# A change to a kernel

A Trainium2 kernel in Tile for eight cores. Each change is traced through the code before it is run; then its result is given, and at the end why.

## The inputs

From the reference program:

~~~python
kernel_name = 'mk_xattn_ffn_d1_seqx_r4_4e5ba6'
~~~

The reference program's inputs, by name, type and shape, before any split over the cores:

~~~text
x: bfloat16 [8, 112, 256]
ctx_768: bfloat16 [8, 375, 192]
L0_xattn_Wq: bfloat16 [256, 256]
L0_xattn_bq: bfloat16 [256]
L0_xattn_Wk: bfloat16 [192, 256]
L0_xattn_bk: bfloat16 [256]
L0_xattn_Wv: bfloat16 [192, 256]
L0_xattn_bv: bfloat16 [256]
L0_xattn_Wo: bfloat16 [256, 256]
L0_xattn_bo: bfloat16 [256]
L0_ffn_W_exp: bfloat16 [256, 1024]
L0_ffn_b_exp: bfloat16 [1024]
L0_ffn_up_weights: bfloat16 [10, 512, 2, 2]
L0_ffn_up_bias: bfloat16 [1024]
L0_ffn_down_weights: bfloat16 [10, 512, 2, 2]
L0_ffn_W_con: bfloat16 [1024, 256]
L0_ffn_b_con: bfloat16 [256]
L0_ffn_down_bias: bfloat16 [256]
~~~

## The kernel

This version passes the check below.

~~~python
import numpy as np
import ml_dtypes
import concourse.bass as bass
from concourse import mybir
BF = mybir.dt.bfloat16
F32 = mybir.dt.float32
I32 = mybir.dt.int32
ALU = mybir.AluOpType
ACTF = mybir.ActivationFunctionType
AX = mybir.AxisListType
T, D, S, CK, H, DH = 112, 256, 375, 192, 16, 16
KP, NCH = 125, 3
ALLC = ("core_a", "core_b", "hbm")
def input_shard_spec():
    return {
        "x": (ALLC, None, None),
        "ctx_768": (ALLC, None, None),
        "L0_ffn_W_exp": (None, ALLC),
        "L0_ffn_b_exp": (ALLC,),
        "L0_ffn_W_con": (None, ALLC),
    }
def _consts():
    c = np.zeros((128, 128 + 4 + 254), np.float32)
    c[:, :128] = np.eye(128)
    p = np.arange(128)
    for h in range(4):
        c[:, 128 + h] = (p % 64) // 16 == h
    off = 132
    for s in range(7):
        n = 2 ** (s + 1)
        c[:, off : off + n] = ((p >> s) & 1)[:, None]
        off += n
    return c.astype(ml_dtypes.bfloat16)
def kernel(tc, ins, outs):
    nc = tc.nc
    out = outs[0]
    V, A, G, PE, SP = nc.vector, nc.scalar, nc.gpsimd, nc.tensor, nc.sync
    ctab = nc.inline_tensor(_consts(), name="ctab")
    with (
        tc.sbuf_pool(name="sb", bufs=1) as sb,
        tc.psum_pool(name="ps", bufs=2) as psS,
        tc.psum_pool(name="po", bufs=1) as psO,
        tc.psum_pool(name="pm", bufs=2) as psM,
    ):
        def pm(shape, dt=F32):
            return psM.tile(shape, dt, name="pm")
        x_sb = sb.tile([T, D], BF, name="x_sb")
        ctx_sb = sb.tile([KP, NCH, CK], BF, name="ctx_sb")
        cst = sb.tile([128, 386], BF, name="cst")
        wq = sb.tile([128, 2, D], BF, name="wq")
        wk = sb.tile([96, 2, D], BF, name="wk")
        wv = sb.tile([96, 2, D], BF, name="wv")
        wo = sb.tile([128, 2, D], BF, name="wo")
        bqk = sb.tile([128, 3, 2], BF, name="bqk")
        rows = sb.tile([1, 3, D], BF, name="rows")
        wex = sb.tile([128, 2, 128], BF, name="wex")
        bex = sb.tile([128, 1], BF, name="bex")
        wco = sb.tile([128, 8, 32], BF, name="wco")
        upb = sb.tile([1, 1024], BF, name="upb")
        w789r = sb.tile([24, 512], BF, name="w789r")
        wt = sb.tile([128, 2, 508], BF, name="wt")
        SP.dma_start(out=x_sb[:], in_=ins["x"][0])
        A.dma_start(out=ctx_sb[:], in_=ins["ctx_768"][0].rearrange("(p c) d -> p c d", c=NCH))
        G.dma_start(out=cst[:], in_=ctab[:, :])
        SP.dma_start(out=wk[:], in_=ins["L0_xattn_Wk"].rearrange("(k p) n -> p k n", k=2))
        A.dma_start(out=wq[:], in_=ins["L0_xattn_Wq"].rearrange("(k p) n -> p k n", k=2))
        for i, n in enumerate(("bq", "bk", "bv")):
            SP.dma_start(out=bqk[:, i], in_=ins["L0_xattn_" + n].rearrange("(k p) -> p k", k=2))
        SP.dma_start(out=wv[:], in_=ins["L0_xattn_Wv"].rearrange("(k p) n -> p k n", k=2))
        pid = SP.partition_id()
        ws = (ins["L0_ffn_up_weights"], ins["L0_ffn_down_weights"])
        for m in (1, 0):
            SP.dma_start(out=w789r[12 * m : 12 * m + 12, :], in_=ws[m][7:10].rearrange("s (q p) a b -> (s q) (p a b)", q=4))
        SP.dma_start(out=wco[:], in_=ins["L0_ffn_W_con"].rearrange("(g p) c -> p g c", g=8))
        SP.dma_start(out=wex[:], in_=ins["L0_ffn_W_exp"].rearrange("(k p) n -> p k n", k=2))
        for s in range(6, -1, -1):
            for m in range(2):
                nb, rep, n = 64 >> s, 2 << s, 4 << s
                src = ws[m][s, bass.ds(pid * 64, 64)]
                src = bass.AP(src.tensor, src.offset, [[n, nb], [0, rep], [1, n]])
                d = wt[:, m, n - 4 : 2 * n - 4]
                SP.dma_start(out=d, in_=src)
        SP.dma_start(out=bex[:], in_=ins["L0_ffn_b_exp"].rearrange("(p o) -> p o", o=1))
        SP.dma_start(out=upb[:], in_=ins["L0_ffn_up_bias"].rearrange("(o n) -> o n", o=1))
        SP.dma_start(out=wo[:], in_=ins["L0_xattn_Wo"].rearrange("(k p) n -> p k n", k=2))
        for i, n in enumerate(("L0_xattn_bo", "L0_ffn_b_con", "L0_ffn_down_bias")):
            SP.dma_start(out=rows[:, i], in_=ins[n].rearrange("(o n) -> o n", o=1))
        ident = cst[:, 0:128]
        hmask = cst[:, 128:132]
        bmask = cst[:, 132:386]
        ones = sb.tile([1, 128], BF, name="ones")
        ohot = sb.tile([1, 33], BF, name="ohot")
        vaug = sb.tile([KP, NCH, H, 17], BF, name="vaug")
        G.memset(ones[:], 1.0)
        ones32 = sb.tile([33, 128], BF, name="ones32")
        G.memset(ones32[32:33, :], 1.0)
        G.memset(ohot[:], 0.0)
        G.memset(ohot[:, 32:33], 1.0)
        G.memset(vaug[:, :, :, 16:17], 1.0)
        a2a_s = sb.tile([128, 8, 65], BF, name="a2a_s")
        a2a_r = sb.tile([128, 8, 65], BF, name="a2a_r")
        u_s = sb.tile([33, 1024], BF, name="u_s")
        u_r = sb.tile([128, 2, 1024], BF, name="u_r")
        d_s = sb.tile([128, D], BF, name="d_s")
        d_r = sb.tile([128, 8, D], BF, name="d_r")
        y_s = sb.tile([T, D], BF, name="y_s")
        y_r = sb.tile([T, 8, D], BF, name="y_r")
        pt = pm([128, 4, 24], BF)
        for ab in range(4):
            PE.transpose(pt[:, ab], w789r[:].rearrange("r (p e) -> r p e", e=4)[:, :, ab], ident[:24, :24])
        w789 = sb.tile([128, 4, 24], F32, name="w789")
        V.tensor_copy(w789[:], pt[:])
        def mix(eng, m, st, X, Y, tmp, w):
            if st == 0:
                pat = "p (h l b) c -> p h l b c"
            elif st == 1:
                pat = "p (h b l) c -> p h l b c"
            else:
                pat = "p (b h l) c -> p h l b c"
            Xv = X.rearrange(pat, h=2, l=2)
            Yv = Y.rearrange(pat, h=2, l=2)
            Wq = w789[:, :, 12 * m + 4 * st : 12 * m + 4 * st + 4].rearrange("p e (h l) -> p e h l", h=2)
            for a in range(2):
                tv = tmp[:, :, 0:w].rearrange("p (h l b) c -> p h l b c", h=2, l=2)
                for b in range(2):
                    e = (2 * a + b) if m == 0 else (2 * b + a)
                    wv_ = Wq[:, e].unsqueeze(3).to_broadcast([128, 2, 2, w])
                    eng.tensor_tensor(out=tv[:, :, :, b], in0=Xv[:, :, :, b], in1=wv_, op=ALU.mult)
                eng.tensor_tensor(out=Yv[:, :, :, a], in0=tv[:, :, :, 0], in1=tv[:, :, :, 1], op=ALU.add)
        z1 = sb.tile([128, 8, 32], F32, name="z1")
        z2 = sb.tile([128, 8, 32], F32, name="z2")
        ztmp = sb.tile([128, 8, 32], F32, name="ztmp")
        mix(G, 1, 2, wco[:], z1[:], ztmp[:], 32)
        mix(G, 1, 1, z1[:], z2[:], ztmp[:], 32)
        mix(G, 1, 0, z2[:], a2a_s[:, :, 33:65], ztmp[:], 32)
        fsel = sb.tile([128, 2, 254], BF, name="fsel")
        wtv = wt[:].rearrange("p m (f b) -> p m f b", b=2)
        V.tensor_copy(fsel[:], wtv[:, :, :, 0])
        for m in range(2):
            V.copy_predicated(fsel[:, m], bmask.bitcast(mybir.dt.uint16), wtv[:, m, :, 1])
        ta = sb.tile([128, 2, 64], F32, name="ta")
        tb = sb.tile([128, 2, 64], F32, name="tb")
        mfull = sb.tile([128, 2, 128], BF, name="mfull")
        V.tensor_copy(ta[:, :, 0:2], fsel[:, :, 0:2])
        cur, nxt = ta, tb
        for s in range(1, 7):
            n = 1 << s
            f = fsel[:, :, 2 * n - 2 : 4 * n - 2].rearrange("p m (q a) -> p m a q", a=2)
            dst = mfull if s == 6 else nxt
            o = dst[:, :, 0 : 2 * n].rearrange("p m (a q) -> p m a q", a=2)
            i0 = cur[:, :, 0:n].unsqueeze(2).to_broadcast([128, 2, 2, n])
            V.tensor_tensor(out=o, in0=i0, in1=f, op=ALU.mult)
            cur, nxt = nxt, cur
        pw = pm([128, 2, 128], BF)
        for k in range(2):
            PE.transpose(pw[:, k], wex[:, k], ident)
        wexT = sb.tile([128, 257], BF, name="wexT")
        A.copy(wexT[:, 0:256].rearrange("p (k n) -> p k n", k=2), pw[:])
        G.tensor_copy(wexT[:, 256:257], bex[:])
        pg = pm([128, 257])
        PE.matmul(pg[:], mfull[:, 0], wexT[:], start=True, stop=True)
        V.tensor_copy(a2a_s[:, :, 0:32], pg[:, 0:256].rearrange("p (s n) -> p s n", s=8))
        V.tensor_copy(a2a_s[:, :, 32:33], pg[:, 256:257].unsqueeze(1).to_broadcast([128, 8, 1]))
        pmt = pm([128, 128], BF)
        PE.transpose(pmt[:], mfull[:, 1], ident)
        mdT = sb.tile([128, 128], BF, name="mdT")
        A.copy(mdT[:], pmt[:])
        cctx = tc.collective(
            replica_groups=[list(range(8))],
            shared_outs=[a2a_r[:], u_r[:], d_r[:], y_r[:]],
            sems=5,
        )
        with cctx as cc:
            n = cc.remote_dma_broadcast_einops(a2a_r[:], a2a_s[:], remote_sem=cc.sems[0], rearrange="R p S a -> S p R a")
            cc.wait_inc(cc.sems[0], n, acquire=[a2a_r[:]])
            y1 = sb.tile([128, 8, 33], F32, name="y1")
            y2 = sb.tile([128, 8, 33], F32, name="y2")
            y3 = sb.tile([128, 8, 33], BF, name="y3")
            ytmp = sb.tile([128, 8, 33], F32, name="ytmp")
            mix(V, 0, 0, a2a_r[:, :, 0:33], y1[:], ytmp[:], 33)
            mix(V, 0, 1, y1[:], y2[:], ytmp[:], 33)
            mix(V, 0, 2, y2[:], y3[:], ytmp[:], 33)
            for hh in range(2):
                pu = pm([33, 512])
                PE.matmul(pu[:], ohot[:], upb[:, 512 * hh : 512 * hh + 512], start=True, stop=False)
                for g in range(4):
                    PE.matmul(pu[:, 128 * g : 128 * g + 128], y3[:, 4 * hh + g], ident, start=False, stop=(g == 3))
                V.tensor_copy(u_s[:, 512 * hh : 512 * hh + 512], pu[:])
            pd = pm([128, 256])
            PE.matmul(pd[:], mdT[:], a2a_r[:, :, 33:65], start=True, stop=True)
            V.tensor_copy(d_s[:], pd[:])
            nu = 0
            for k in range(2):
                nu += cc.remote_dma_broadcast_einops(u_r[:, k], u_s[16 * k : 16 * k + 16, :], remote_sem=cc.sems[1 + 3 * k], repeat="R p f -> S (R p) f")
                cc.wait_inc(cc.sems[1 + 3 * k], 16, acquire=[u_r[:, k]])
            n = cc.remote_dma_broadcast_einops(d_r[:], d_s[:], remote_sem=cc.sems[2], repeat="R p f -> S p R f")
            cc.wait_inc(cc.sems[2], n, acquire=[d_r[:]])
            def rsqrt(var, y, name):
                xh = sb.tile([T, 1], F32, name=name + "xh")
                ib = sb.tile([T, 1], I32, name=name + "ib")
                tt = sb.tile([T, 1], F32, name=name + "tt")
                V.tensor_scalar(out=xh[:], in0=var, scalar1=1e-5, scalar2=0.5, op0=ALU.add, op1=ALU.mult)
                V.tensor_single_scalar(out=ib[:], in_=xh[:].bitcast(I32), scalar=1, op=ALU.logical_shift_right)
                V.tensor_scalar(out=y[:].bitcast(I32), in0=ib[:], scalar1=-1.0, scalar2=float(0x5F3759DF - 0x400000), op0=ALU.mult, op1=ALU.add)
                for _ in range(2):
                    V.scalar_tensor_tensor(out=tt[:], in0=y[:], scalar=y[:], in1=xh[:], op0=ALU.mult, op1=ALU.mult)
                    V.tensor_scalar(out=y[:], in0=tt[:], scalar1=-1.5, scalar2=y[:], op0=ALU.add, op1=ALU.mult)
            def lnorm(src, name, perm=False):
                st = sb.tile([T, 6], F32, name=name + "st")
                mv = sb.tile([T, 2], F32, name=name + "mv")
                rs = sb.tile([T, 1], F32, name=name + "rs")
                o = sb.tile([T, D], BF, name=name + "o")
                V.bn_stats(out=st[:], in_=src)
                V.bn_aggr(out=mv[:], in_=st[:])
                rsqrt(mv[:, 1:2], rs, name)
                ov, iv = o[:], src
                if perm:
                    ov = ov.rearrange("t (k r p) -> t r k p", k=2, r=8)
                    iv = iv.rearrange("t (r k p) -> t r k p", r=8, k=2)
                V.tensor_scalar(out=ov, in0=iv, scalar1=mv[:, 0:1], scalar2=rs[:], op0=ALU.subtract, op1=ALU.mult)
                return o
            pc = pm([96, 2, NCH, 128], BF)
            for c in range(NCH):
                for k in range(2):
                    PE.transpose(pc[:, k, c, 0:KP], ctx_sb[:, c, 96 * k : 96 * k + 96], ident[:KP, :KP])
            ctxT = sb.tile([96, 2, KP * NCH], BF, name="ctxT")
            A.copy(ctxT[:].rearrange("p k (c n) -> p k c n", c=NCH), pc[:, :, :, 0:KP])
            xn = lnorm(x_sb[:], "ln1")
            px = pm([128, 2, T], BF)
            for k in range(2):
                PE.transpose(px[:, k], xn[:, 128 * k : 128 * k + 128], ident[:T, :T])
            xnT = sb.tile([128, 2, T], BF, name="xnT")
            V.tensor_copy(xnT[:], px[:])
            kT = sb.tile([128, 2, KP * NCH], BF, name="kT")
            qb = sb.tile([128, 2, 4, T], BF, name="qb")
            bq32 = sb.tile([128, 3, 2], F32, name="bq32")
            G.tensor_copy(bq32[:], bqk[:])
            for g in range(2):
                pk = pm([128, KP * NCH])
                for k in range(2):
                    PE.matmul(pk[:], wk[:, k, 128 * g : 128 * g + 128], ctxT[:, k], start=(k == 0), stop=(k == 1))
                A.activation(kT[:, g], pk[:], ACTF.Identity, bias=bq32[:, 1, g : g + 1])
                pq = pm([128, T])
                for k in range(2):
                    PE.matmul(pq[:], wq[:, k, 128 * g : 128 * g + 128], xnT[:, k], start=(k == 0), stop=(k == 1))
                V.scalar_tensor_tensor(
                    out=qb[:, g],
                    in0=pq[:].unsqueeze(1).to_broadcast([128, 4, T]),
                    scalar=bq32[:, 0, g : g + 1],
                    in1=hmask.unsqueeze(2).to_broadcast([128, 4, T]),
                    op0=ALU.add,
                    op1=ALU.mult,
                )
            for c in range(NCH):
                pv = pm([KP, D])
                for k in range(2):
                    PE.matmul(pv[:], ctxT[:, k, KP * c : KP * c + KP], wv[:, k], start=(k == 0), stop=(k == 1))
                V.tensor_copy(vaug[:, c, :, 0:16], pv[:].rearrange("p (h d) -> p h d", h=H))
            attn = sb.tile([T, H, DH], BF, name="attn")
            rden = sb.tile([T, H], F32, name="rden")
            attnT = sb.tile([128, 2, T], BF, name="attnT")
            for g in range(2):
                po = psO.tile([T, 8, 17], F32, name="po")
                for c in range(NCH):
                    psc = psS.tile([KP, 2, 512], F32, name="psc")
                    for q in range(2):
                        PE.matmul(
                            psc[:, q, 0:448],
                            kT[64 * q : 64 * q + 64, g, KP * c : KP * c + KP],
                            qb[64 * q : 64 * q + 64, g],
                            start=True,
                            stop=True,
                        )
                    pexp = sb.tile([KP, 8, T], BF, name=f"pexp{g}{c}")
                    A.activation(pexp[:].rearrange("p (q h) t -> p q (h t)", q=2), psc[:, :, 0:448], ACTF.Exp, scale=0.25)
                    for h in range(8):
                        PE.matmul(po[:, h], pexp[:, h], vaug[:, c, 8 * g + h], start=(c == 0 and h == 0), stop=(c == 2 and h == 7))
                V.reciprocal(rden[:, 8 * g : 8 * g + 8], po[:, :, 16])
                V.tensor_tensor(
                    out=attn[:, 8 * g : 8 * g + 8],
                    in0=po[:, :, 0:16],
                    in1=rden[:, 8 * g : 8 * g + 8].unsqueeze(2).to_broadcast([T, 8, 16]),
                    op=ALU.mult,
                )
                pa = pm([128, T], BF)
                PE.transpose(pa[:], attn[:, 8 * g : 8 * g + 8].rearrange("p h d -> p (h d)"), ident[:T, :T])
                V.tensor_scalar(out=attnT[:, g], in0=pa[:], scalar1=bq32[:, 2, g : g + 1], scalar2=None, op0=ALU.add)
            px1 = pm([T, D])
            PE.matmul(px1[:], ones[:, 0:T], rows[:, 0], start=True, stop=False)
            for g in range(2):
                PE.matmul(px1[:], attnT[:, g], wo[:, g], start=False, stop=(g == 1))
            x1 = sb.tile([T, D], F32, name="x1")
            V.tensor_tensor(out=x1[:], in0=px1[:], in1=x_sb[:], op=ALU.add)
            xn2 = lnorm(x1[:], "ln2", perm=True)
            px2 = pm([128, 2, T], BF)
            for k in range(2):
                PE.transpose(px2[:, k], xn2[:, 128 * k : 128 * k + 128], ident[:T, :T])
            xn2T = sb.tile([128, 2, T], BF, name="xn2T")
            V.tensor_copy(xn2T[:], px2[:])
            gT = sb.tile([128, 8, T], BF, name="gT")
            for hh in range(2):
                ph = pm([128, 4, T])
                for g in range(4):
                    gg = 4 * hh + g
                    PE.matmul(ph[:, g], u_s[32:33, 128 * gg : 128 * gg + 128], ones32[32:33, 0:T], start=(g == 0), stop=False)
                    for k in range(2):
                        PE.matmul(ph[:, g], u_r[:, k, 128 * gg : 128 * gg + 128], xn2T[:, k], start=False, stop=(g == 3 and k == 1))
                A.activation(gT[:, 4 * hh : 4 * hh + 4], ph[:], ACTF.Gelu)
            py = pm([T, D])
            for i in (1, 2):
                PE.matmul(py[:], ones[:, 0:T], rows[:, i], start=(i == 1), stop=False)
            for g in range(8):
                PE.matmul(py[:], gT[:, g], d_r[:, g], start=False, stop=(g == 7))
            V.tensor_tensor(out=y_s[:], in0=py[:], in1=x1[:], op=ALU.add)
            n = cc.remote_dma_broadcast_einops(y_r[:], y_s[:], remote_sem=cc.sems[3], repeat="R p f -> S p R f")
            cc.wait_inc(cc.sems[3], n, acquire=[y_r[:]])
        SP.dma_start(out=out.rearrange("r p f -> p r f"), in_=y_r[:])
~~~

## The check

Each version is built for the chip and then run in the instruction-level simulator with its race detector on. The run must end, and the outputs must be finite and agree with the reference within bounds. A version can fail by a data race, a semaphore race, a deadlock, NaN or inf, wrong values, a read of memory that it has not written, or a refusal by the build. The simulator fills memory that was never written with NaN and refuses most reads of bytes that still belong to an earlier tile. Tile gives a tile its slot at its first write; tiles of one tag take their slots in the order in which the code first writes them, while other ready work may be reordered; a deadlock over slots is found when the kernel is built.

## Change 1, to the kernel above

~~~diff
--- before.py
+++ after.py
@@ -1,13 +1,11 @@
 import numpy as np
 import ml_dtypes
 import concourse.bass as bass
-from concourse import mybir
+from concourse import masks, mybir
 BF = mybir.dt.bfloat16
 F32 = mybir.dt.float32
-I32 = mybir.dt.int32
 ALU = mybir.AluOpType
 ACTF = mybir.ActivationFunctionType
-AX = mybir.AxisListType
 T, D, S, CK, H, DH = 112, 256, 375, 192, 16, 16
 KP, NCH = 125, 3
 ALLC = ("core_a", "core_b", "hbm")
@@ -17,301 +15,356 @@
         "ctx_768": (ALLC, None, None),
         "L0_ffn_W_exp": (None, ALLC),
         "L0_ffn_b_exp": (ALLC,),
-        "L0_ffn_W_con": (None, ALLC),
     }
-def _consts():
-    c = np.zeros((128, 128 + 4 + 254), np.float32)
-    c[:, :128] = np.eye(128)
-    p = np.arange(128)
-    for h in range(4):
-        c[:, 128 + h] = (p % 64) // 16 == h
-    off = 132
+def _block_consts():
+    c = np.zeros((128, 7 * 128 + 127), np.float32)
+    b, r = np.arange(128)[:, None] // 64, np.arange(128)[:, None] % 64
+    i = np.arange(128)[None, :]
     for s in range(7):
-        n = 2 ** (s + 1)
-        c[:, off : off + n] = ((p >> s) & 1)[:, None]
-        off += n
+        c[:, 128 * s : 128 * s + 128] = ((i >> (s + 1)) == (r >> s)) & (((i >> s) & 1) == b)
+        n = 1 << s
+        c[:, 896 + n - 1 : 896 + 2 * n - 1] = (r % n) == np.arange(n)[None, :]
     return c.astype(ml_dtypes.bfloat16)
+def _sel_consts():
+    c = np.zeros((8, 24, 4, 28), np.float32)
+    for core in range(8):
+        b0, b1, b2 = core & 1, (core >> 1) & 1, core >> 2
+        for m in range(2):
+            for g0 in range(2):
+                c[core, 12 * m + 2 * b2 + b1, 2 * g0 + b0, 14 * m + g0] = 1
+                for g1 in range(2):
+                    c[core, 12 * m + 4 + 2 * b2 + g0, 2 * g1 + b1, 14 * m + 2 + 2 * g1 + g0] = 1
+                    for g2 in range(2):
+                        c[core, 12 * m + 8 + 2 * g1 + g0, 2 * g2 + b2, 14 * m + 6 + 4 * g2 + 2 * g1 + g0] = 1
+    return c.reshape(8 * 24, 112).astype(ml_dtypes.bfloat16)
 def kernel(tc, ins, outs):
     nc = tc.nc
     out = outs[0]
     V, A, G, PE, SP = nc.vector, nc.scalar, nc.gpsimd, nc.tensor, nc.sync
-    ctab = nc.inline_tensor(_consts(), name="ctab")
+    ctab = nc.inline_tensor(_block_consts(), name="ctab")
+    stab = nc.inline_tensor(_sel_consts(), name="stab")
     with (
         tc.sbuf_pool(name="sb", bufs=1) as sb,
         tc.psum_pool(name="ps", bufs=2) as psS,
         tc.psum_pool(name="po", bufs=1) as psO,
         tc.psum_pool(name="pm", bufs=2) as psM,
+        tc.psum_pool(name="pf", bufs=1) as psF,
     ):
         def pm(shape, dt=F32):
             return psM.tile(shape, dt, name="pm")
-        x_sb = sb.tile([T, D], BF, name="x_sb")
-        ctx_sb = sb.tile([KP, NCH, CK], BF, name="ctx_sb")
-        cst = sb.tile([128, 386], BF, name="cst")
-        wq = sb.tile([128, 2, D], BF, name="wq")
-        wk = sb.tile([96, 2, D], BF, name="wk")
-        wv = sb.tile([96, 2, D], BF, name="wv")
-        wo = sb.tile([128, 2, D], BF, name="wo")
-        bqk = sb.tile([128, 3, 2], BF, name="bqk")
-        rows = sb.tile([1, 3, D], BF, name="rows")
-        wex = sb.tile([128, 2, 128], BF, name="wex")
-        bex = sb.tile([128, 1], BF, name="bex")
-        wco = sb.tile([128, 8, 32], BF, name="wco")
-        upb = sb.tile([1, 1024], BF, name="upb")
-        w789r = sb.tile([24, 512], BF, name="w789r")
-        wt = sb.tile([128, 2, 508], BF, name="wt")
-        SP.dma_start(out=x_sb[:], in_=ins["x"][0])
-        A.dma_start(out=ctx_sb[:], in_=ins["ctx_768"][0].rearrange("(p c) d -> p c d", c=NCH))
-        G.dma_start(out=cst[:], in_=ctab[:, :])
+        def pf(shape, dt=F32):
+            return psF.tile(shape, dt, name="pf")
+        def st(shape, dt, name):
+            return sb.tile(shape, dt, name=name)
+        x_sb = st([T, D], BF, "x_sb")
+        ctx_sb = st([KP, NCH, CK], BF, "ctx_sb")
+        cst = st([128, 1023], BF, "cst")
+        sel = st([24, 112], BF, "sel")
+        wq = st([128, 2, D], BF, "wq")
+        wk = st([96, 2, D], BF, "wk")
+        wv = st([96, 2, D], BF, "wv")
+        wo = st([128, 2, D], BF, "wo")
+        bqk = st([128, 3, 2], BF, "bqk")
+        rows = st([1, 3, D], BF, "rows")
+        wex = st([128, 2, 128], BF, "wex")
+        wexT = st([128, 257], BF, "wexT")
+        wco = st([128, 8, D], BF, "wco")
+        upb = st([1, 1024], BF, "upb")
+        w789r = st([24, 512], BF, "w789r")
+        wt = st([128, 2, 7, 4], BF, "wt")
+        ws = (ins["L0_ffn_up_weights"], ins["L0_ffn_down_weights"])
+        def col(i):
+            return ins[i].rearrange("(k p) -> p k", k=2)
+        SP.dma_start(out=ctx_sb[:], in_=ins["ctx_768"][0].rearrange("(p c) d -> p c d", c=NCH))
+        A.dma_start(out=x_sb[:], in_=ins["x"][0])
         SP.dma_start(out=wk[:], in_=ins["L0_xattn_Wk"].rearrange("(k p) n -> p k n", k=2))
         A.dma_start(out=wq[:], in_=ins["L0_xattn_Wq"].rearrange("(k p) n -> p k n", k=2))
-        for i, n in enumerate(("bq", "bk", "bv")):
-            SP.dma_start(out=bqk[:, i], in_=ins["L0_xattn_" + n].rearrange("(k p) -> p k", k=2))
+        SP.dma_start(out=bqk[:, 1], in_=col("L0_xattn_bk"))
+        SP.dma_start(out=bqk[:, 0], in_=col("L0_xattn_bq"))
         SP.dma_start(out=wv[:], in_=ins["L0_xattn_Wv"].rearrange("(k p) n -> p k n", k=2))
+        SP.dma_start(out=cst[:], in_=ctab[:, :])
         pid = SP.partition_id()
-        ws = (ins["L0_ffn_up_weights"], ins["L0_ffn_down_weights"])
-        for m in (1, 0):
+        for m in range(2):
+            src = ws[m][0:7, bass.ds(pid * 64, 64)]
+            for b in range(2):
+                SP.dma_start(out=wt[64 * b : 64 * b + 64, m], in_=src.rearrange("s r a b -> r s (a b)"))
+        SP.dma_start(out=sel[:], in_=stab[bass.ds(pid * 24, 24), :])
+        for m in range(2):
             SP.dma_start(out=w789r[12 * m : 12 * m + 12, :], in_=ws[m][7:10].rearrange("s (q p) a b -> (s q) (p a b)", q=4))
+        SP.dma_start(out=wex[:], in_=ins["L0_ffn_W_exp"].rearrange("(k p) n -> p k n", k=2))
+        SP.dma_start(out=wexT[:, 256:257], in_=ins["L0_ffn_b_exp"].rearrange("(p o) -> p o", o=1))
+        SP.dma_start(out=bqk[:, 2], in_=col("L0_xattn_bv"))
         SP.dma_start(out=wco[:], in_=ins["L0_ffn_W_con"].rearrange("(g p) c -> p g c", g=8))
-        SP.dma_start(out=wex[:], in_=ins["L0_ffn_W_exp"].rearrange("(k p) n -> p k n", k=2))
-        for s in range(6, -1, -1):
-            for m in range(2):
-                nb, rep, n = 64 >> s, 2 << s, 4 << s
-                src = ws[m][s, bass.ds(pid * 64, 64)]
-                src = bass.AP(src.tensor, src.offset, [[n, nb], [0, rep], [1, n]])
-                d = wt[:, m, n - 4 : 2 * n - 4]
-                SP.dma_start(out=d, in_=src)
-        SP.dma_start(out=bex[:], in_=ins["L0_ffn_b_exp"].rearrange("(p o) -> p o", o=1))
+        SP.dma_start(out=wo[:], in_=ins["L0_xattn_Wo"].rearrange("(k p) n -> p k n", k=2))
         SP.dma_start(out=upb[:], in_=ins["L0_ffn_up_bias"].rearrange("(o n) -> o n", o=1))
-        SP.dma_start(out=wo[:], in_=ins["L0_xattn_Wo"].rearrange("(k p) n -> p k n", k=2))
         for i, n in enumerate(("L0_xattn_bo", "L0_ffn_b_con", "L0_ffn_down_bias")):
             SP.dma_start(out=rows[:, i], in_=ins[n].rearrange("(o n) -> o n", o=1))
-        ident = cst[:, 0:128]
-        hmask = cst[:, 128:132]
-        bmask = cst[:, 132:386]
-        ones = sb.tile([1, 128], BF, name="ones")
-        ohot = sb.tile([1, 33], BF, name="ohot")
-        vaug = sb.tile([KP, NCH, H, 17], BF, name="vaug")
+        idt = st([128, 128], BF, "idt")
+        hmask = st([128, 4], BF, "hmask")
+        ones = st([8, 128], BF, "ones")
+        vaug = st([KP, NCH, H, 17], BF, "vaug")
+        epst = st([T, 1], F32, "epst")
+        warm = st([128, 512], BF, "warm")
+        V.memset(warm[:], 0.0)
+        V.memset(epst[:], 1e-5)
+        masks.make_identity(nc, idt[:])
+        ident = idt[:]
+        V.tensor_reduce(out=hmask[:], in_=idt[:].rearrange("p (s h e) -> p h s e", s=2, h=4), axis=mybir.AxisListType.XY, op=ALU.max)
         G.memset(ones[:], 1.0)
-        ones32 = sb.tile([33, 128], BF, name="ones32")
-        G.memset(ones32[32:33, :], 1.0)
-        G.memset(ohot[:], 0.0)
-        G.memset(ohot[:, 32:33], 1.0)
         G.memset(vaug[:, :, :, 16:17], 1.0)
-        a2a_s = sb.tile([128, 8, 65], BF, name="a2a_s")
-        a2a_r = sb.tile([128, 8, 65], BF, name="a2a_r")
-        u_s = sb.tile([33, 1024], BF, name="u_s")
-        u_r = sb.tile([128, 2, 1024], BF, name="u_r")
-        d_s = sb.tile([128, D], BF, name="d_s")
-        d_r = sb.tile([128, 8, D], BF, name="d_r")
-        y_s = sb.tile([T, D], BF, name="y_s")
-        y_r = sb.tile([T, 8, D], BF, name="y_r")
-        pt = pm([128, 4, 24], BF)
-        for ab in range(4):
-            PE.transpose(pt[:, ab], w789r[:].rearrange("r (p e) -> r p e", e=4)[:, :, ab], ident[:24, :24])
-        w789 = sb.tile([128, 4, 24], F32, name="w789")
-        V.tensor_copy(w789[:], pt[:])
-        def mix(eng, m, st, X, Y, tmp, w):
-            if st == 0:
-                pat = "p (h l b) c -> p h l b c"
-            elif st == 1:
-                pat = "p (h b l) c -> p h l b c"
-            else:
-                pat = "p (b h l) c -> p h l b c"
-            Xv = X.rearrange(pat, h=2, l=2)
-            Yv = Y.rearrange(pat, h=2, l=2)
-            Wq = w789[:, :, 12 * m + 4 * st : 12 * m + 4 * st + 4].rearrange("p e (h l) -> p e h l", h=2)
-            for a in range(2):
-                tv = tmp[:, :, 0:w].rearrange("p (h l b) c -> p h l b c", h=2, l=2)
-                for b in range(2):
-                    e = (2 * a + b) if m == 0 else (2 * b + a)
-                    wv_ = Wq[:, e].unsqueeze(3).to_broadcast([128, 2, 2, w])
-                    eng.tensor_tensor(out=tv[:, :, :, b], in0=Xv[:, :, :, b], in1=wv_, op=ALU.mult)
-                eng.tensor_tensor(out=Yv[:, :, :, a], in0=tv[:, :, :, 0], in1=tv[:, :, :, 1], op=ALU.add)
-        z1 = sb.tile([128, 8, 32], F32, name="z1")
-        z2 = sb.tile([128, 8, 32], F32, name="z2")
-        ztmp = sb.tile([128, 8, 32], F32, name="ztmp")
-        mix(G, 1, 2, wco[:], z1[:], ztmp[:], 32)
-        mix(G, 1, 1, z1[:], z2[:], ztmp[:], 32)
-        mix(G, 1, 0, z2[:], a2a_s[:, :, 33:65], ztmp[:], 32)
-        fsel = sb.tile([128, 2, 254], BF, name="fsel")
-        wtv = wt[:].rearrange("p m (f b) -> p m f b", b=2)
-        V.tensor_copy(fsel[:], wtv[:, :, :, 0])
-        for m in range(2):
-            V.copy_predicated(fsel[:, m], bmask.bitcast(mybir.dt.uint16), wtv[:, m, :, 1])
-        ta = sb.tile([128, 2, 64], F32, name="ta")
-        tb = sb.tile([128, 2, 64], F32, name="tb")
-        mfull = sb.tile([128, 2, 128], BF, name="mfull")
-        V.tensor_copy(ta[:, :, 0:2], fsel[:, :, 0:2])
-        cur, nxt = ta, tb
-        for s in range(1, 7):
-            n = 1 << s
-            f = fsel[:, :, 2 * n - 2 : 4 * n - 2].rearrange("p m (q a) -> p m a q", a=2)
-            dst = mfull if s == 6 else nxt
-            o = dst[:, :, 0 : 2 * n].rearrange("p m (a q) -> p m a q", a=2)
-            i0 = cur[:, :, 0:n].unsqueeze(2).to_broadcast([128, 2, 2, n])
-            V.tensor_tensor(out=o, in0=i0, in1=f, op=ALU.mult)
-            cur, nxt = nxt, cur
-        pw = pm([128, 2, 128], BF)
+        for _ in range(5):
+            pw0 = psS.tile([128, 2, 512], F32, name="psc")
+            PE.matmul(pw0[:, 0], warm[:, 0:128], warm[:], start=True, stop=True)
+        u_p = st([128, 2, 1024], BF, "u_p")
+        a_r = st([128, 8, 2, 128], BF, "a_r")
+        u_s = st([128, 2, 128], BF, "u_s")
+        u_r = st([128, 2, 8, 128], BF, "u_r")
+        b_s = st([1, 1024], BF, "b_s")
+        b_r = st([8, 1024], BF, "b_r")
+        d_s = st([128, D], BF, "d_s")
+        d_r = st([128, 8, D], BF, "d_r")
+        y_s = st([T, D], BF, "y_s")
+        y_r = st([T, 8, D], BF, "y_r")
+        def lnorm(src, name):
+            sta = st([T, 6], F32, name + "st")
+            mv = st([T, 2], F32, name + "mv")
+            ln = st([T, 1], F32, name + "ln")
+            rs = st([T, 1], F32, name + "rs")
+            o = st([T, D], BF, name + "o")
+            V.bn_stats(out=sta[:], in_=src)
+            V.bn_aggr(out=mv[:], in_=sta[:])
+            A.activation(ln[:], mv[:, 1:2], ACTF.Ln, bias=epst[:])
+            A.activation(rs[:], ln[:], ACTF.Exp, scale=-0.5)
+            V.tensor_scalar(out=o[:], in0=src, scalar1=mv[:, 0:1], scalar2=rs[:], op0=ALU.subtract, op1=ALU.mult)
+            return o
+        pc = pm([96, 2, NCH, 128], BF)
+        for c in range(NCH):
+            for k in range(2):
+                PE.transpose(pc[:, k, c, 0:KP], ctx_sb[:, c, 96 * k : 96 * k + 96], ident[:KP, :KP])
+        ctxT = st([96, 2, KP * NCH], BF, "ctxT")
+        ctv = ctxT[:].rearrange("p k (c n) -> p k c n", c=NCH)
+        A.copy(ctv[:, 0], pc[:, 0, :, 0:KP])
+        V.tensor_copy(ctv[:, 1], pc[:, 1, :, 0:KP])
+        xn = lnorm(x_sb[:], "ln1")
+        px = pm([128, 2, T], BF)
         for k in range(2):
-            PE.transpose(pw[:, k], wex[:, k], ident)
-        wexT = sb.tile([128, 257], BF, name="wexT")
-        A.copy(wexT[:, 0:256].rearrange("p (k n) -> p k n", k=2), pw[:])
-        G.tensor_copy(wexT[:, 256:257], bex[:])
-        pg = pm([128, 257])
-        PE.matmul(pg[:], mfull[:, 0], wexT[:], start=True, stop=True)
-        V.tensor_copy(a2a_s[:, :, 0:32], pg[:, 0:256].rearrange("p (s n) -> p s n", s=8))
-        V.tensor_copy(a2a_s[:, :, 32:33], pg[:, 256:257].unsqueeze(1).to_broadcast([128, 8, 1]))
-        pmt = pm([128, 128], BF)
-        PE.transpose(pmt[:], mfull[:, 1], ident)
-        mdT = sb.tile([128, 128], BF, name="mdT")
-        A.copy(mdT[:], pmt[:])
+            PE.transpose(px[:, k], xn[:, 128 * k : 128 * k + 128], ident[:T, :T])
+        xnT = st([128, 2, T], BF, "xnT")
+        V.tensor_copy(xnT[:], px[:])
+        kT = st([128, 2, KP * NCH], BF, "kT")
+        qb = st([128, 2, 4, T], BF, "qb")
+        bq32 = st([128, 3, 2], F32, "bq32")
+        G.tensor_copy(bq32[:, 0:2], bqk[:, 0:2])
+        G.tensor_copy(bq32[:, 2], bqk[:, 2])
+        def proj(g):
+            pk = pm([128, KP * NCH])
+            for k in range(2):
+                PE.matmul(pk[:], wk[:, k, 128 * g : 128 * g + 128], ctxT[:, k], start=(k == 0), stop=(k == 1))
+            A.activation(kT[:, g], pk[:], ACTF.Identity, bias=bq32[:, 1, g : g + 1])
+            pq = pm([128, T])
+            for k in range(2):
+                PE.matmul(pq[:], wq[:, k, 128 * g : 128 * g + 128], xnT[:, k], start=(k == 0), stop=(k == 1))
+            V.scalar_tensor_tensor(
+                out=qb[:, g],
+                in0=pq[:].unsqueeze(1).to_broadcast([128, 4, T]),
+                scalar=bq32[:, 0, g : g + 1],
+                in1=hmask[:].unsqueeze(2).to_broadcast([128, 4, T]),
+                op0=ALU.add,
+                op1=ALU.mult,
+            )
+        def vproj(c):
+            pv = pm([KP, D])
+            for k in range(2):
+                PE.matmul(pv[:], ctxT[:, k, KP * c : KP * c + KP], wv[:, k], start=(k == 0), stop=(k == 1))
+            V.tensor_copy(vaug[:, c, :, 0:16], pv[:].rearrange("p (h d) -> p h d", h=H))
+        attn = st([T, H, DH], BF, "attn")
+        rden = st([T, H], F32, "rden")
+        attnT = st([128, 2, T], BF, "attnT")
+        def scores(g, c):
+            psc = psS.tile([KP, 2, 512], F32, name="psc")
+            for q in range(2):
+                PE.matmul(
+                    psc[:, q, 0:448],
+                    kT[64 * q : 64 * q + 64, g, KP * c : KP * c + KP],
+                    qb[64 * q : 64 * q + 64, g],
+                    start=True,
+                    stop=True,
+                )
+            pexp = st([KP, 8, T], BF, f"pexp{g}{c}")
+            A.activation(pexp[:].rearrange("p (q h) t -> p q (h t)", q=2), psc[:, :, 0:448], ACTF.Exp, scale=0.25)
+            return pexp
+        def pvmm(g, c, po, pexp):
+            for h in range(8):
+                PE.matmul(po[:, h], pexp[:, h], vaug[:, c, 8 * g + h], start=(c == 0 and h == 0), stop=(c == 2 and h == 7))
+        def norm(g, po):
+            V.reciprocal(rden[:, 8 * g : 8 * g + 8], po[:, :, 16])
+            V.tensor_tensor(
+                out=attn[:, 8 * g : 8 * g + 8],
+                in0=po[:, :, 0:16],
+                in1=rden[:, 8 * g : 8 * g + 8].unsqueeze(2).to_broadcast([T, 8, 16]),
+                op=ALU.mult,
+            )
+            pa = pm([128, T], BF)
+            PE.transpose(pa[:], attn[:, 8 * g : 8 * g + 8].rearrange("p h d -> p (h d)"), ident[:T, :T])
+            V.tensor_scalar(out=attnT[:, g], in0=pa[:], scalar1=bq32[:, 2, g : g + 1], scalar2=None, op0=ALU.add)
+        proj(0)
+        pe = {}
+        pe[0, 0] = scores(0, 0)
+        pe[0, 1] = scores(0, 1)
+        proj(1)
+        for c in range(NCH):
+            vproj(c)
+        pe[0, 2] = scores(0, 2)
+        po = psO.tile([T, 8, 17], F32, name="po")
+        pvmm(0, 0, po, pe[0, 0])
+        pe[1, 0] = scores(1, 0)
+        pvmm(0, 1, po, pe[0, 1])
+        pe[1, 1] = scores(1, 1)
+        pvmm(0, 2, po, pe[0, 2])
+        pe[1, 2] = scores(1, 2)
+        norm(0, po)
+        po = psO.tile([T, 8, 17], F32, name="po")
+        for c in range(NCH):
+            pvmm(1, c, po, pe[1, c])
+        norm(1, po)
         cctx = tc.collective(
             replica_groups=[list(range(8))],
-            shared_outs=[a2a_r[:], u_r[:], d_r[:], y_r[:]],
+            shared_outs=[a_r[:], u_r[:], b_r[:], d_r[:], y_r[:]],
             sems=5,
         )
         with cctx as cc:
-            n = cc.remote_dma_broadcast_einops(a2a_r[:], a2a_s[:], remote_sem=cc.sems[0], rearrange="R p S a -> S p R a")
-            cc.wait_inc(cc.sems[0], n, acquire=[a2a_r[:]])
-            y1 = sb.tile([128, 8, 33], F32, name="y1")
-            y2 = sb.tile([128, 8, 33], F32, name="y2")
-            y3 = sb.tile([128, 8, 33], BF, name="y3")
-            ytmp = sb.tile([128, 8, 33], F32, name="ytmp")
-            mix(V, 0, 0, a2a_r[:, :, 0:33], y1[:], ytmp[:], 33)
-            mix(V, 0, 1, y1[:], y2[:], ytmp[:], 33)
-            mix(V, 0, 2, y2[:], y3[:], ytmp[:], 33)
-            for hh in range(2):
-                pu = pm([33, 512])
-                PE.matmul(pu[:], ohot[:], upb[:, 512 * hh : 512 * hh + 512], start=True, stop=False)
-                for g in range(4):
-                    PE.matmul(pu[:, 128 * g : 128 * g + 128], y3[:, 4 * hh + g], ident, start=False, stop=(g == 3))
-                V.tensor_copy(u_s[:, 512 * hh : 512 * hh + 512], pu[:])
-            pd = pm([128, 256])
-            PE.matmul(pd[:], mdT[:], a2a_r[:, :, 33:65], start=True, stop=True)
-            V.tensor_copy(d_s[:], pd[:])
-            nu = 0
-            for k in range(2):
-                nu += cc.remote_dma_broadcast_einops(u_r[:, k], u_s[16 * k : 16 * k + 16, :], remote_sem=cc.sems[1 + 3 * k], repeat="R p f -> S (R p) f")
-                cc.wait_inc(cc.sems[1 + 3 * k], 16, acquire=[u_r[:, k]])
-            n = cc.remote_dma_broadcast_einops(d_r[:], d_s[:], remote_sem=cc.sems[2], repeat="R p f -> S p R f")
-            cc.wait_inc(cc.sems[2], n, acquire=[d_r[:]])
-            def rsqrt(var, y, name):
-                xh = sb.tile([T, 1], F32, name=name + "xh")
-                ib = sb.tile([T, 1], I32, name=name + "ib")
-                tt = sb.tile([T, 1], F32, name=name + "tt")
-                V.tensor_scalar(out=xh[:], in0=var, scalar1=1e-5, scalar2=0.5, op0=ALU.add, op1=ALU.mult)
-                V.tensor_single_scalar(out=ib[:], in_=xh[:].bitcast(I32), scalar=1, op=ALU.logical_shift_right)
-                V.tensor_scalar(out=y[:].bitcast(I32), in0=ib[:], scalar1=-1.0, scalar2=float(0x5F3759DF - 0x400000), op0=ALU.mult, op1=ALU.add)
-                for _ in range(2):
-                    V.scalar_tensor_tensor(out=tt[:], in0=y[:], scalar=y[:], in1=xh[:], op0=ALU.mult, op1=ALU.mult)
-                    V.tensor_scalar(out=y[:], in0=tt[:], scalar1=-1.5, scalar2=y[:], op0=ALU.add, op1=ALU.mult)
-            def lnorm(src, name, perm=False):
-                st = sb.tile([T, 6], F32, name=name + "st")
-                mv = sb.tile([T, 2], F32, name=name + "mv")
-                rs = sb.tile([T, 1], F32, name=name + "rs")
-                o = sb.tile([T, D], BF, name=name + "o")
-                V.bn_stats(out=st[:], in_=src)
-                V.bn_aggr(out=mv[:], in_=st[:])
-                rsqrt(mv[:, 1:2], rs, name)
-                ov, iv = o[:], src
-                if perm:
-                    ov = ov.rearrange("t (k r p) -> t r k p", k=2, r=8)
-                    iv = iv.rearrange("t (r k p) -> t r k p", r=8, k=2)
-                V.tensor_scalar(out=ov, in0=iv, scalar1=mv[:, 0:1], scalar2=rs[:], op0=ALU.subtract, op1=ALU.mult)
-                return o
-            pc = pm([96, 2, NCH, 128], BF)
-            for c in range(NCH):
-                for k in range(2):
-                    PE.transpose(pc[:, k, c, 0:KP], ctx_sb[:, c, 96 * k : 96 * k + 96], ident[:KP, :KP])
-            ctxT = sb.tile([96, 2, KP * NCH], BF, name="ctxT")
-            A.copy(ctxT[:].rearrange("p k (c n) -> p k c n", c=NCH), pc[:, :, :, 0:KP])
-            xn = lnorm(x_sb[:], "ln1")
-            px = pm([128, 2, T], BF)
-            for k in range(2):
-                PE.transpose(px[:, k], xn[:, 128 * k : 128 * k + 128], ident[:T, :T])
-            xnT = sb.tile([128, 2, T], BF, name="xnT")
-            V.tensor_copy(xnT[:], px[:])
-            kT = sb.tile([128, 2, KP * NCH], BF, name="kT")
-            qb = sb.tile([128, 2, 4, T], BF, name="qb")
-            bq32 = sb.tile([128, 3, 2], F32, name="bq32")
-            G.tensor_copy(bq32[:], bqk[:])
-            for g in range(2):
-                pk = pm([128, KP * NCH])
-                for k in range(2):
-                    PE.matmul(pk[:], wk[:, k, 128 * g : 128 * g + 128], ctxT[:, k], start=(k == 0), stop=(k == 1))
-                A.activation(kT[:, g], pk[:], ACTF.Identity, bias=bq32[:, 1, g : g + 1])
-                pq = pm([128, T])
-                for k in range(2):
-                    PE.matmul(pq[:], wq[:, k, 128 * g : 128 * g + 128], xnT[:, k], start=(k == 0), stop=(k == 1))
-                V.scalar_tensor_tensor(
-                    out=qb[:, g],
-                    in0=pq[:].unsqueeze(1).to_broadcast([128, 4, T]),
-                    scalar=bq32[:, 0, g : g + 1],
-                    in1=hmask.unsqueeze(2).to_broadcast([128, 4, T]),
-                    op0=ALU.add,
-                    op1=ALU.mult,
-                )
-            for c in range(NCH):
-                pv = pm([KP, D])
-                for k in range(2):
-                    PE.matmul(pv[:], ctxT[:, k, KP * c : KP * c + KP], wv[:, k], start=(k == 0), stop=(k == 1))
-                V.tensor_copy(vaug[:, c, :, 0:16], pv[:].rearrange("p (h d) -> p h d", h=H))
-            attn = sb.tile([T, H, DH], BF, name="attn")
-            rden = sb.tile([T, H], F32, name="rden")
-            attnT = sb.tile([128, 2, T], BF, name="attnT")
-            for g in range(2):
-                po = psO.tile([T, 8, 17], F32, name="po")
-                for c in range(NCH):
-                    psc = psS.tile([KP, 2, 512], F32, name="psc")
-                    for q in range(2):
-                        PE.matmul(
-                            psc[:, q, 0:448],
-                            kT[64 * q : 64 * q + 64, g, KP * c : KP * c + KP],
-                            qb[64 * q : 64 * q + 64, g],
-                            start=True,
-                            stop=True,
-                        )
-                    pexp = sb.tile([KP, 8, T], BF, name=f"pexp{g}{c}")
-                    A.activation(pexp[:].rearrange("p (q h) t -> p q (h t)", q=2), psc[:, :, 0:448], ACTF.Exp, scale=0.25)
-                    for h in range(8):
-                        PE.matmul(po[:, h], pexp[:, h], vaug[:, c, 8 * g + h], start=(c == 0 and h == 0), stop=(c == 2 and h == 7))
-                V.reciprocal(rden[:, 8 * g : 8 * g + 8], po[:, :, 16])
-                V.tensor_tensor(
-                    out=attn[:, 8 * g : 8 * g + 8],
-                    in0=po[:, :, 0:16],
-                    in1=rden[:, 8 * g : 8 * g + 8].unsqueeze(2).to_broadcast([T, 8, 16]),
+            pcs = pf([128, 28])
+            for e in range(4):
+                PE.matmul(pcs[:], w789r[:].rearrange("r (p e) -> r p e", e=4)[:, :, e], sel[:, 28 * e : 28 * e + 28], start=(e == 0), stop=(e == 3))
+            pcv = pcs[:].rearrange("p (m v) -> p m v", m=2)
+            c78 = st([128, 2, 2, 2], F32, "c78")
+            call = st([128, 2, 2, 4], F32, "call")
+            c7s = st([128, 2, 14], F32, "c7s")
+            V.tensor_copy(c7s[:], pcv)
+            G.tensor_tensor(
+                out=c78[:],
+                in0=c7s[:, :, 2:6].rearrange("p m (a g) -> p m a g", a=2),
+                in1=c7s[:, :, 0:2].unsqueeze(2).to_broadcast([128, 2, 2, 2]),
+                op=ALU.mult,
+            )
+            G.tensor_tensor(
+                out=call[:],
+                in0=c7s[:, :, 6:14].rearrange("p m (a g) -> p m a g", a=2),
+                in1=c78[:].rearrange("p m a g -> p m (a g)").unsqueeze(2).to_broadcast([128, 2, 2, 4]),
+                op=ALU.mult,
+            )
+            cv = call[:].rearrange("p m a g -> p m (a g)")
+            dc = st([128, 8, 128], BF, "dc")
+            G.tensor_tensor(
+                out=dc[:],
+                in0=ident.unsqueeze(1).to_broadcast([128, 8, 128]),
+                in1=cv[:, 0].unsqueeze(2).to_broadcast([128, 8, 128]),
+                op=ALU.mult,
+            )
+            wsel = st([128, 2, 7, 2], BF, "wsel")
+            wtv = wt[:].rearrange("p m s (a b) -> p m s a b", b=2)
+            for b in range(2):
+                G.tensor_copy(wsel[64 * b : 64 * b + 64], wtv[64 * b : 64 * b + 64, :, :, :, b])
+            wexp = st([128, 508], BF, "wexp")
+            pfs = pf([128, 508])
+            for s in range(7):
+                n = 1 << s
+                seg = slice(4 * n - 4, 8 * n - 4)
+                G.tensor_tensor(
+                    out=wexp[:, seg].rearrange("p (m a q) -> p m a q", m=2, a=2),
+                    in0=wsel[:, :, s].unsqueeze(3).to_broadcast([128, 2, 2, n]),
+                    in1=cst[:, 896 + n - 1 : 896 + 2 * n - 1].unsqueeze(1).unsqueeze(1).to_broadcast([128, 2, 2, n]),
                     op=ALU.mult,
                 )
-                pa = pm([128, T], BF)
-                PE.transpose(pa[:], attn[:, 8 * g : 8 * g + 8].rearrange("p h d -> p (h d)"), ident[:T, :T])
-                V.tensor_scalar(out=attnT[:, g], in0=pa[:], scalar1=bq32[:, 2, g : g + 1], scalar2=None, op0=ALU.add)
+                PE.matmul(pfs[:, seg], cst[:, 128 * s : 128 * s + 128], wexp[:, seg], start=(s == 0), stop=(s == 6))
+            ta = st([128, 2, 64], F32, "ta")
+            tb = st([128, 2, 64], F32, "tb")
+            mfull = st([128, 2, 128], BF, "mfull")
+            V.tensor_copy(ta[:, :, 0:2], pfs[:, 0:4].rearrange("p (m a) -> p m a", m=2))
+            cur, nxt = ta, tb
+            for s in range(1, 7):
+                n = 1 << s
+                dst = mfull if s == 6 else nxt
+                V.tensor_tensor(
+                    out=dst[:, :, 0 : 2 * n].rearrange("p m (a q) -> p m a q", a=2),
+                    in0=cur[:, :, 0:n].unsqueeze(2).to_broadcast([128, 2, 2, n]),
+                    in1=pfs[:, 4 * n - 4 : 8 * n - 4].rearrange("p (m a q) -> p m a q", m=2, a=2),
+                    op=ALU.mult,
+                )
+                cur, nxt = nxt, cur
+            pw = pf([128, 2, 128], BF)
+            for k in range(2):
+                PE.transpose(pw[:, k], wex[:, k], ident)
+            V.tensor_copy(wexT[:, 0:256].rearrange("p (k n) -> p k n", k=2), pw[:])
+            pg = pf([128, 257])
+            PE.matmul(pg[:], mfull[:, 0], wexT[:], start=True, stop=True)
+            gTx = st([128, 257], BF, "gTx")
+            V.tensor_copy(gTx[:], pg[:])
+            for hh in range(2):
+                dch = dc[:, 4 * hh : 4 * hh + 4].rearrange("p g j -> p (g j)")
+                for k in range(2):
+                    pu = pf([128, 512])
+                    PE.matmul(pu[:], gTx[:, 128 * k : 128 * k + 128], dch, start=True, stop=True)
+                    V.tensor_copy(u_p[:, k, 512 * hh : 512 * hh + 512], pu[:])
+                pb = pf([1, 512])
+                PE.matmul(pb[:], gTx[:, 256:257], dch, start=True, stop=True)
+                V.tensor_copy(b_s[:, 512 * hh : 512 * hh + 512], pb[:])
+            n = cc.remote_dma_broadcast_einops(a_r[:], u_p[:], remote_sem=cc.sems[0], rearrange="R p k (S f) -> S p R k f")
+            cc.wait_inc(cc.sems[0], n, acquire=[a_r[:]])
+            pus = pf([128, 256])
+            for r in range(8):
+                PE.matmul(pus[:], ident, a_r[:, r].rearrange("p k f -> p (k f)"), start=(r == 0), stop=(r == 7))
+            V.tensor_copy(u_s[:].rearrange("p k f -> p (k f)"), pus[:])
+            n = cc.remote_dma_broadcast_einops(u_r[:], u_s[:], remote_sem=cc.sems[1], repeat="R p k f -> S p k R f")
+            cc.wait_inc(cc.sems[1], n, acquire=[u_r[:]])
+            n = cc.remote_dma_broadcast_einops(b_r[:], b_s[:], remote_sem=cc.sems[2], repeat="R p f -> S (R p) f")
+            cc.wait_inc(cc.sems[2], n, acquire=[b_r[:]])
+            pmt = pf([128, 128], BF)
+            PE.transpose(pmt[:], mfull[:, 1], ident)
+            mdT = st([128, 8, 128], BF, "mdT")
+            V.tensor_tensor(
+                out=mdT[:],
+                in0=pmt[:].unsqueeze(1).to_broadcast([128, 8, 128]),
+                in1=cv[:, 1].unsqueeze(2).to_broadcast([128, 8, 128]),
+                op=ALU.mult,
+            )
+            pd = pf([128, 256])
+            for g in range(8):
+                PE.matmul(pd[:], mdT[:, g], wco[:, g], start=(g == 0), stop=(g == 7))
+            V.tensor_copy(d_s[:], pd[:])
+            n = cc.remote_dma_broadcast_einops(d_r[:], d_s[:], remote_sem=cc.sems[3], repeat="R p f -> S p R f")
+            cc.wait_inc(cc.sems[3], n, acquire=[d_r[:]])
             px1 = pm([T, D])
-            PE.matmul(px1[:], ones[:, 0:T], rows[:, 0], start=True, stop=False)
+            PE.matmul(px1[:], ones[0:1, 0:T], rows[:, 0], start=True, stop=False)
             for g in range(2):
                 PE.matmul(px1[:], attnT[:, g], wo[:, g], start=False, stop=(g == 1))
-            x1 = sb.tile([T, D], F32, name="x1")
+            x1 = st([T, D], F32, "x1")
             V.tensor_tensor(out=x1[:], in0=px1[:], in1=x_sb[:], op=ALU.add)
-            xn2 = lnorm(x1[:], "ln2", perm=True)
+            ph = psS.tile([128, 2, 512], F32, name="psc")
+            for hh in range(2):
+                for g in range(4):
+                    gs = 512 * hh + 128 * g
+                    PE.matmul(ph[:, hh, T * g : T * g + T], upb[:, gs : gs + 128], ones[0:1, 0:T], start=(g == 0), stop=False)
+                    PE.matmul(ph[:, hh, T * g : T * g + T], b_r[:, gs : gs + 128], ones[:, 0:T], start=False, stop=False)
+            py = psO.tile([T, D], F32, name="po")
+            for i in (1, 2):
+                PE.matmul(py[:], ones[0:1, 0:T], rows[:, i], start=(i == 1), stop=False)
+            xn2 = lnorm(x1[:], "ln2")
             px2 = pm([128, 2, T], BF)
             for k in range(2):
                 PE.transpose(px2[:, k], xn2[:, 128 * k : 128 * k + 128], ident[:T, :T])
-            xn2T = sb.tile([128, 2, T], BF, name="xn2T")
+            xn2T = st([128, 2, T], BF, "xn2T")
             V.tensor_copy(xn2T[:], px2[:])
-            gT = sb.tile([128, 8, T], BF, name="gT")
+            gT = st([128, 8, T], BF, "gT")
             for hh in range(2):
-                ph = pm([128, 4, T])
                 for g in range(4):
-                    gg = 4 * hh + g
-                    PE.matmul(ph[:, g], u_s[32:33, 128 * gg : 128 * gg + 128], ones32[32:33, 0:T], start=(g == 0), stop=False)
                     for k in range(2):
-                        PE.matmul(ph[:, g], u_r[:, k, 128 * gg : 128 * gg + 128], xn2T[:, k], start=False, stop=(g == 3 and k == 1))
-                A.activation(gT[:, 4 * hh : 4 * hh + 4], ph[:], ACTF.Gelu)
-            py = pm([T, D])
-            for i in (1, 2):
-                PE.matmul(py[:], ones[:, 0:T], rows[:, i], start=(i == 1), stop=False)
+                        gs = 512 * hh + 128 * g
+                        PE.matmul(ph[:, hh, T * g : T * g + T], u_r[:, k, 4 * hh + g], xn2T[:, k], start=False, stop=(g == 3 and k == 1))
+                A.activation(gT[:, 4 * hh : 4 * hh + 4].rearrange("p g t -> p (g t)"), ph[:, hh, 0:448], ACTF.Gelu)
             for g in range(8):
                 PE.matmul(py[:], gT[:, g], d_r[:, g], start=False, stop=(g == 7))
             V.tensor_tensor(out=y_s[:], in0=py[:], in1=x1[:], op=ALU.add)
-            n = cc.remote_dma_broadcast_einops(y_r[:], y_s[:], remote_sem=cc.sems[3], repeat="R p f -> S p R f")
-            cc.wait_inc(cc.sems[3], n, acquire=[y_r[:]])
+            n = cc.remote_dma_broadcast_einops(y_r[:], y_s[:], remote_sem=cc.sems[4], repeat="R p f -> S p R f")
+            cc.wait_inc(cc.sems[4], n, acquire=[y_r[:]])
         SP.dma_start(out=out.rearrange("r p f -> p r f"), in_=y_r[:])
~~~

### Trace

1. Hunks in order.
   - Imports: `masks` is added; `I32` and `AX` go.
   - Input spec: `L0_ffn_W_con` is no longer sharded; `wco` becomes `[128, 8, 256]`.
   - Constants: `_block_consts` is 128 x 1023, `_sel_consts` is 192 x 112.
   - Pools: a new `pf` with bufs=1.
   - Loads: `wt` `[128,2,7,4]`, `sel`, and `wexT[:, 256:257]` directly.
   - `idt`, `hmask`, `epst` and `warm` are made on chip, with five warm-up matmuls in tag `psc`.
   - `lnorm` uses Ln and Exp.
   - Attention moves ahead of the collective and is software-pipelined.
   - FFN weights: `pcs`, `dc`, `pfs`, `mfull`, `u_p`, exchange into `a_r`, sum, broadcast into `u_r`, plus `b_r`, `d_r`, `y_r` on sems 0 to 4.
   - Tail: `ph` in tag `psc`, `py` in tag `po`, no permutation in `ln2`.

2. PSUM space. `psc` is 2 x 512 x 4 = 4096 bytes, two banks, bufs=2: four banks. `po` takes one, `pm` two, `pf` one. The sum is 8, exactly the 8 banks. The largest `pf` tile is `[128, 512]` F32 = 2048 bytes; `pfs` is 508 x 4 = 2032. `pc` is 2 x 3 x 128 x 2 = 1536. `py` is 1024 bytes in the `po` bank. All fit.

3. Slot order in `pf`, one slot. First writes run `pcs`, `pfs`, `pw`, `pg`, `pu`/`pb` (six), `pus`, `pmt`, `pd`. Does any tile need a later one before release? `pcs` ends at the `c7s` copy. `pfs` ends at the s=6 product into `mfull`. `pg` needs `mfull` and `wexT`, both already produced. `pu` needs `gTx` and `dc`, and `dc` comes from `c7s`. `pus` waits for `a_r`, whose senders need only `u_p`. `pmt` and `pd` follow. No cycle.

4. Slots in `pm`, `psc` and `po`. `pa` of g=0 needs `po`, fed by `vaug` and `pexp`, whose `pv` and `psc` tiles are earlier in order. The second `po` is first written after `norm(0, po)` has read the first. `py` follows `norm(1, po)`. Warm tiles have no reader, so each is released after its matmul. `ph` waits only for earlier exponentials. `px2` needs `x1`, which ends `px1`. No loop forms.

5. Accumulation bits. In `pfs`, only s=0 has `start`. It clears the whole bank over four quadrants. s=1 writes columns 4..12, s=3 writes 28..60, s=6 writes 252..508; all are disjoint, bits clear, so each overwrites. This is the PSUM page's first idiom in the Trainium skill. In `ph`, each `hh` owns a bank; g=0's `upb` matmul starts, later g's first matmul finds clear bits, then `b_r` and two `u_r` matmuls add. g=3 ends at column 448. `po` starts at c=0, h=0 and follows the same rule.

6. Does `pfs` equal the old `fsel`? Row k = 64b + r holds `wsel[k,m,s,a]` = w[m][s][r][a][b]. `wexp` keeps it where r % n == q. `cst` keeps i with i >> (s+1) == r >> s and bit s of i equal to b. So `pfs[i,(m,a,q)]` = w at r = (i >> (s+1))·n + q, selected b. The old load had block i // (2<<s), pair q, and mask (p >> s) & 1: the same element. s=0: n=1, column 896. s=3: n=8, columns 903..911. s=6: n=64, columns 959..1023, the table's end. `mfull` multiplies one SBUF and one PSUM operand, legal on VectorE.

7. Cross-core coefficients. Old stage 7 paired bit 0, with row 2h+l = 2·b2+b1 and entry 2a+b. `sel` row `12 * m + 2 * b2 + b1`, entry `2 * g0 + b0` matches. Stage 8: input bits (b2, b1, g0), row 4+2·b2+g0, entry 2·g1+b1 matches pattern `(h b l)`. Stage 9: row 8+2·g1+g0, entry 2·g2+b2 matches `(b h l)`. For core 5, b0=1, b1=0, b2=1: stage 7 row 2, entries 1 and 3. `c78` and `call` multiply into g = 4g2+2g1+g0. The old m=1 mix applied transposes in stages 9, 8, 7, which is the same path product from core to g.

8. Up path. `pu[m,(g,j)]` = `gTx[j,128k+m]`·c[j,g], because `dc` is diagonal. Block S goes to core S; `pus` sums r=0..7 by identity with start at 0 and stop at 7. `u_r[:, k, 4 * hh + g]` has D row 128k+p, matching unpermuted `xn2T`. The old permutation matched the old `(R p)` layout of 16 partitions; both ends changed together.

9. Bias path. `pb` lies on partition 0 and goes to `b_s`. `b_r` stacks eight cores on partitions 0..7. `ones[:, 0:T]` is 8 rows, so K=8 sums all contributions; `upb` is added once from `ones[0:1]`. Consistent.

10. Down path. `mdT[k,g,m]` = M[m,k]·c1[k,g]. Eight matmuls with `wco[:, g]` of 256 columns need full `W_con`, now unsharded. The result `d_s[m, :]` is the core's hidden block, and `d_r[:, g]` meets `gT[:, g]`.

11. First writers. `hmask`: the maximum over `(s, e)` of the identity gives (p % 64)//16 == h. `bq32[:, 2]` is written by its own copy. `wexT` column 256 comes by DMA and the rest by V. `wsel` covers both halves, `vaug` column 16 the memset. `epst` is `[T,1]`. `pc` column 125 of each slot is never read. Every GpSimd operand is SBUF: `c7s` was copied out for that purpose.

12. Semaphores. Indices 0..4, one send and one wait of `n` each; no index is reused. Each receive buffer is filled once and acquired before its reader. Each is listed in `shared_outs`. Could two sends meet one wait? No, the five are distinct.

13. Numerics. exp(-0.5·ln(var+1e-5)) is the inverse square root and positive; the ScalarE page's ULP budgets are small against bf16. Added bf16 roundings in `dc`, `gTx`, `u_p` are comparable to the old `a2a_s` and `y3`.

14. Weighing. No fault follows. The riskiest new accesses are the exchange `"R p k (S f) -> S p R k f"` and the one-partition `b_s` send, whose shapes agree but whose builder handling is not printed. The bank sharing in `pfs` closes by `start=(s == 0)`. The forecast is a pass.

Verdict before the run: it passes the check (chance of passing: 82 in 100).

### Result

The version passed the check.

## Why change 1 passed

A near version failed with a data race:

~~~text
concourse.bass_interp.WorkerRaceCondition: Worker process crashed during simulation: 1 (exit code 1), 2 (exit code 1), 3 (exit code 1), 4 (exit code 1), 5 (exit code 1), 6 (exit code 1), 7 (exit code 1), 8 (exit code 1)
Worker 1 raised bass_rust.RaceCondition: Multi-core race on u_p_176: prior op issued by core 0, current op issued by core 7 (detected on core 0)
READ(u_p_176) without proper synchronization with prior op WRITE(u_p_176) which is core 0 DVE instruction #31, but this READ is only synchronized with core 0 DVE instructions through #0.
[cut]
~~~

From that version to this one (the hunks that bear on the fault; 7 others are left out):

~~~diff
--- before.py
+++ after.py
@@ -316,8 +310,11 @@
                 PE.matmul(pb[:], gTx[:, 256:257], dch, start=True, stop=True)
                 V.tensor_copy(b_s[:, 512 * hh : 512 * hh + 512], pb[:])
-            n = cc.remote_dma_broadcast_einops(u_s[:], u_p[:], remote_sem=cc.sems[0], reduce="R (S p) k f -> S p k f", op=ALU.add, local_sem=cc.sems[5])
-            cc.wait_inc(cc.sems[0], n, acquire_for_writing=[u_p[:]])
-            cc.wait_inc(cc.sems[5], nc.gpsimd.remote_dma_broadcast_local_sem_inc, acquire=[u_s[:]], acquire_for_writing=[u_p[:]])
-            n = cc.remote_dma_broadcast_einops(u_r[:], u_s[:], remote_sem=cc.sems[1], repeat="R p k f -> S (R p) k f")
+            n = cc.remote_dma_broadcast_einops(a_r[:], u_p[:], remote_sem=cc.sems[0], rearrange="R p k (S f) -> S p R k f")
+            cc.wait_inc(cc.sems[0], n, acquire=[a_r[:]])
+            pus = pf([128, 256])
+            for r in range(8):
+                PE.matmul(pus[:], ident, a_r[:, r].rearrange("p k f -> p (k f)"), start=(r == 0), stop=(r == 7))
+            V.tensor_copy(u_s[:].rearrange("p k f -> p (k f)"), pus[:])
+            n = cc.remote_dma_broadcast_einops(u_r[:], u_s[:], remote_sem=cc.sems[1], repeat="R p k f -> S p k R f")
             cc.wait_inc(cc.sems[1], n, acquire=[u_r[:]])
             n = cc.remote_dma_broadcast_einops(b_r[:], b_s[:], remote_sem=cc.sems[2], repeat="R p f -> S (R p) f")
@@ -364,5 +361,5 @@
                     for k in range(2):
                         gs = 512 * hh + 128 * g
-                        PE.matmul(ph[:, hh, T * g : T * g + T], u_r[:, k, gs : gs + 128], xn2T[:, k], start=False, stop=(g == 3 and k == 1))
+                        PE.matmul(ph[:, hh, T * g : T * g + T], u_r[:, k, 4 * hh + g], xn2T[:, k], start=False, stop=(g == 3 and k == 1))
                 A.activation(gT[:, 4 * hh : 4 * hh + 4].rearrange("p g t -> p (g t)"), ph[:, hh, 0:448], ACTF.Gelu)
             for g in range(8):
~~~

The place that broke in the near version is the sum of the eight cores' up-projection parts held in `u_p`. The near version forms it with `reduce="R (S p) k f -> S p k f"`. A reducing broadcast is a read: each receiver pulls its slice from every core's `u_p`. Core 7's pull was ordered after core 0's DVE only through instruction #0, while core 0's DVE write #31 fills `u_p`; the message names both sides. The `acquire_for_writing=[u_p[:]]` waits did not supply that order: on `u_p` they hold only core 0's own later writes, and no printed line tells core 7 that core 0's copy is done.

The passing version uses `rearrange="R p k (S f) -> S p R k f"`, a push. Each core reads only its own `u_p`, behind its own `V.tensor_copy(u_p[:, k, 512 * hh : 512 * hh + 512], pu[:])`, an order Tile derives from the tile accesses. Arrival is counted on `cc.sems[0]`, and `acquire=[a_r[:]]` holds the eight `pus` matmuls until all sources have landed. The add moves to TensorE, locally, so no core reads a peer's unsignalled buffer. The deciding rule, pull against push, is a settled tool fact; the message shows the missing order.

On a chip. No chip run of this version is shown, and a pass in the simulator leaves that open.

The trace in hindsight. The forecast was right. Step 12 decided it, with step 8: one push and one acquired receive buffer per semaphore. It did not say that a push reads only the sender's own `u_p`, the point on which the near version failed. Step 14 left open whether the builder handles the `a_r` exchange and the one-partition `b_s` send; the pass settles both for this simulator. Step 13's claim about precision was a judgement without figures, and the ScalarE page prints no budget for `Ln`; the pass shows only that the outputs stayed within the bounds.

To carry over. When a cross-core sum changes between a reducing broadcast and a push with a local add, check who reads whose buffer: a pull needs the peers' writes ordered before it, and the source's own later-write waits do not give that.
